# A change to a kernel

A Trainium2 kernel in raw Bass. Each change is traced through the code before it is run; then its result is given, and at the end why.

## The inputs

From the reference program:

~~~python
kernel_name = 'mk_adaln_ffn_d1_seqx_r8_f2ea4c'
~~~

The reference program's inputs, by name, type and shape:

~~~text
x: float32 [32, 32, 256]
itok_B_0_6: int32 [32]
L0_cond_W: float32 [256, 256]
L0_cond_A: float32 [8, 16, 256]
L0_cond_Bm: float32 [8, 256, 16]
L0_cond_scalings: float32 [8]
L0_ffn_w_gate: float32 [8, 256]
L0_ffn_w1: float32 [8, 704, 256]
L0_ffn_w2: float32 [8, 256, 704]
L0_ffn_w3: float32 [8, 704, 256]
~~~

## The kernel

This version passes the check below. Parts that the changes do not touch are left out, as marked.

~~~python
from contextlib import ExitStack
import concourse.bass as bass
from concourse import mybir
P = 128
TOKENS = 1024
DIM = 256
KC = DIM // P
HALF = 512
HALVES = TOKENS // HALF
BATCH, SEQ = 32, 32
ADAPTERS, RANK = 8, 16
EXPERTS = 8
HIDDEN = 704
FULL = HIDDEN // P
TAIL = HIDDEN - FULL * P
TILES = TOKENS // P
PAIRS = EXPERTS // 2
TOP = 2
IN_HALF = TILES // HALVES
ITEM_COLS = 2 * KC * P
TAILS_AT = FULL * ITEM_COLS
DOWN_AT = TAILS_AT + KC * 2 * TAIL
W_COLS = DOWN_AT + FULL * DIM
STACK_AT = W_COLS
HI_COLS = W_COLS + DIM
SLOT_COLS = HI_COLS + W_COLS
RING = 4
RING_SHIFT = 2
PIECES = [slice(0, 2 * ITEM_COLS), slice(2 * ITEM_COLS, DOWN_AT), slice(DOWN_AT, W_COLS)]
HI_PIECES = [PIECES[0], PIECES[1], slice(DOWN_AT, HI_COLS)]
RAW_LOADS = [16, 16, 48]
PK_A = 0
PK_W = PK_A + KC * P
PK_B = PK_W + KC * DIM
PK_G = PK_B + DIM
PK_S = PK_G + KC * EXPERTS
PK_COLS = PK_S + 1
SLOTS = (TOP * TOKENS + EXPERTS * (P - 1)) // P
STEPS = 3
ITEMS = SLOTS * STEPS
WIDTH = [4 * P, 4 * P, 3 * P]
UNITS = [2 * P, 2 * P, P + TAIL]
CHOICES = TOP * TILES
SELECTED = 1
GU_BANKS = 4
HBUFS = 3
WARM_UP = 11
DIRECT = 2
SENT = SLOTS - DIRECT
PER_WORD = 6
WORDS = (SLOTS + 1) // PER_WORD
BITS = 4
GATHERED = 3
EARLY_SENDS = 5
LATE_SLOTS = (1, GATHERED + 1)
FIRST_TILES = 4
LOADED = [(GATHERED + 1, 6), (6, 10), (10, 14), (14, SLOTS)]
SCATTERED = {4: (0, 2), 5: (2, 4), 6: (4, 5), 7: (5, 7)}
PACE = 42
SHARES_AT = ITEMS - 22
SHARE_PARTS = 6
SHARES_BEHIND = 12
STAGED = 1
STAGED_LOW = 3
Q_IN = 128.0
LUT_MIN = -128.0
EXP_POLY = [1.2659316303564871e-11, 9.735014572243017e-09, 6.169693278934574e-06,
            0.0031588352285325527, 1.2130615711212158, 310.5437927246094, 39749.59375]
KEY_OFFSET = 8.0 * (1 - LUT_MIN / 2)
ROUND_SIGNED = 1.5 * 2.0 ** 23
ROUND_POSITIVE = 2.0 ** 23
ALU = mybir.AluOpType
ACT = mybir.ActivationFunctionType
# ... lines 74 to 79 left out
AX_X = mybir.AxisListType.X
def moe_kernel(nc, x_dram, pack_dram, idx_dram, w_dram, wtail_dram, comb_dram, out_dram):
    c_dram = nc.dram_tensor("cond_rows", (TOKENS, DIM), F32, kind="Internal").ap()
    xs_dram = nc.dram_tensor("slot_rows", (SLOTS * P, DIM), F32, kind="Internal").ap()
    y_dram = nc.dram_tensor("expert_rows", (TOP * TOKENS + SLOTS * P, DIM), F32, kind="Internal").ap()
    share_dram = nc.dram_tensor("shares", (P * TOP * TILES, 1), F32, kind="Internal").ap()
    with ExitStack() as ctx:
        def sb(name, shape, dt=F32):
            return ctx.enter_context(nc.sbuf_tensor(name, shape, dt))
        def ps(name):
            return ctx.enter_context(nc.psum_tensor(name, [P, HALF], F32))
        def sem(name):
            return ctx.enter_context(nc.semaphore(name))
        zeros = sb("zeros", [P, P], F32R)
        ident = sb("ident", [P, P])
        before = sb("before", [P, P], F16)
# ... lines 96 to 134 left out
        weight = sb("weight", [P, CHOICES])
# ... lines 136 to 154 left out
        with ExitStack() as early:
            def sb_early(name, shape, dt=F32):
                return early.enter_context(nc.sbuf_tensor(name, shape, dt))
# ... lines 158 to 171 left out
        with ExitStack() as under:
            at_low = ((STAGED_LOW + RING_SHIFT) % RING) * SLOT_COLS + HI_COLS
            under.enter_context(nc.sbuf_tensor("under_raw_low", [P, at_low], F32))
            raw_low = under.enter_context(nc.sbuf_tensor("raw_low", [P, W_COLS], F32))
        w_all = sb("w_all", [P, RING * SLOT_COLS], F32R)
        y_back = rows[:, 0:TOP * TILES, :].rearrange("p (k t) d -> p k t d", k=TOP)
        picks = logits[:, :].rearrange("p (t r) -> p t r", r=P)
        x_back = raw[:, 0:KC * TOKENS].rearrange("p (c t) -> p c t", c=KC)
        out_sb = raw[:, KC * TOKENS:2 * KC * TOKENS].rearrange("p (c t) -> p c t", c=KC)
# ... lines 181 to 187 left out
        gu = [ps(f"gu{i}") for i in range(GU_BANKS)]
# ... lines 189 to 196 left out
        pool_step = sem("pool_step")
# ... lines 198 to 247 left out
        h_hi_ready = sem("h_hi_ready")
        h_lo_ready = sem("h_lo_ready")
        down_done = sem("down_done")
        y_out = sem("y_out")
        scattered = sem("scattered")
        x_back_in = sem("x_back_in")
        y_in = [sem(f"y_in{i}") for i in range(HALVES)]
        y1_scaled = sem("y1_scaled")
        mixed = sem("mixed")
        weight_ready = sem("weight_ready")
        rows_zeroed = sem("rows_zeroed")
        share_out = sem("share_out")
        share_at_ready = sem("share_at_ready")
        share_in = sem("share_in")
        places_ready = sem("places_ready")
        y_hi_ready = sem("y_hi_ready")
        joined = sem("joined")
        out_ready = sem("out_ready")
        out_stored = sem("out_stored")
        def tok_of(h):
            return slice(h * HALF, (h + 1) * HALF)
        def as_f32(ap):
            return ap.bitcast(F32)
        def ring_at(e):
            return ((e + RING_SHIFT) % RING) * SLOT_COLS
        def hi_part(e, cols):
            return w_all[:, ring_at(e) + cols.start:ring_at(e) + cols.stop]
        def lo_part(e, cols):
            return w_all[:, ring_at(e) + HI_COLS + cols.start:ring_at(e) + HI_COLS + cols.stop]
        def stack_part(e, part):
            return w_all[part, ring_at(e) + STACK_AT:ring_at(e) + STACK_AT + DIM]
        def from_raw(e):
            return stage if e == STAGED else raw_low if e == STAGED_LOW else raw
        def raw_tail(e, part=slice(0, P)):
            return raw_low_tail[part, :] if e == STAGED_LOW else from_raw(e)[part, W_COLS:HI_COLS]
        def landed_of(e):
            return stage_in if e == STAGED else raw_low_in if e == STAGED_LOW else raw_in
        def in_raw_before(e):
            return 0 if e == STAGED + 1 else STAGED_LOW - 1 if e == STAGED_LOW + 1 else e - 1
        def turn_of(e):
            return 0 if e in (STAGED, STAGED_LOW) else e - (e > STAGED) - (e > STAGED_LOW)
        def turned_at(s):
            return 2 if s + 1 in LATE_SLOTS else 1
        LOW_HALF = slice(0, TAIL)
        def step_of(i):
            return i // STEPS, i % STEPS
# ... lines 294 to 301 left out
        def _(sp):
            for kc in range(KC):
                sp.dma_start(x[:, kc, 0:HALF], x_dram[:, kc, 0:HALF]).then_inc(x_in[kc], 16)
            sp.dma_start(x[:, :, HALF:], x_dram[:, :, HALF:]).then_inc(x_in[2], 16)
            def raw_weights(e):
                landed = landed_of(e)
                for k, cols in enumerate(PIECES):
                    if turn_of(e) and k < 2:
                        sp.wait_ge(raw_free[k], turn_of(e))
                    elif turn_of(e):
                        sp.wait_ge(w_ready, in_raw_before(e) + 1)
                    if e == STAGED + 1 and k == 1:
                        sp.wait_ge(rows_in[1], 16)
                    sp.dma_start(from_raw(e)[:, cols], w_dram[e, :, cols]).then_inc(landed[k], 16)
                for half in range(2):
                    sp.dma_start(raw_tail(e, slice(half * TAIL, (half + 1) * TAIL)),
                                 wtail_dram[e // 2, (e % 2) * TAIL:(e % 2 + 1) * TAIL, :]).then_inc(landed[2], 16)
            raw_weights(0)
            sp.wait_ge(zeros_ready, 1)
            sp.dma_start(xs_dram[LOADED[0][0] * P:, :].rearrange("(p r) (h d) -> p (r h) d", p=P, h=KC),
                         as_f32(zeros[:, :]).unsqueeze(1).broadcast_to(
                             [P, (SLOTS - LOADED[0][0]) * KC, P])).then_inc(slots_zeroed, 16)
            raw_weights(1)
            raw_weights(2)
            sp.wait_ge(xt_done, 1)
            raw_weights(STAGED_LOW)
            def slot_rows(g):
                first, stop = LOADED[g]
                sp.dma_start(rows[:, first:stop, :],
                             xs_dram[first * P:stop * P, :].rearrange("(s p) d -> p s d", p=P)).then_inc(loaded[g], 16)
            for i in range(2):
                sp.wait_ge(c_sent[i], 16 * TOP * FIRST_TILES)
            slot_rows(0)
            sp.wait_ge(w_ready, STAGED + 1)
            for g in range(1, len(LOADED)):
                slot_rows(g)
            sp.dma_start(y_dram[0:TOP * TOKENS, :].rearrange("(p r) (h d) -> p (r h) d", p=P, h=KC),
                         as_f32(zeros[:, :]).unsqueeze(1).broadcast_to(
                             [P, TOP * TILES * KC, P])).then_inc(rows_zeroed, 16)
            for e in range(4, EXPERTS):
                raw_weights(e)
            sp.wait_ge(w_ready, EXPERTS)
            sp.dma_start(x_back, x_dram[:, :, :]).then_inc(x_back_in, 16)
            sp.wait_ge(scattered, 16 * SENT)
            back = y_dram[0:TOP * TOKENS, :].rearrange("(k h p t) d -> k h p t d", k=TOP, h=HALVES, p=P)
            for h in range(HALVES):
                for k in range(TOP):
                    sp.dma_start(y_back[:, k, h * IN_HALF:(h + 1) * IN_HALF, :], back[k, h]).then_inc(y_in[h], 16)
            for b in range(KC * HALVES):
                sp.wait_ge(out_ready, b + 1)
                h, c = b // KC, b % KC
                sp.dma_start(out_dram[:, c, tok_of(h)], out_sb[:, c, tok_of(h)]).then_inc(out_stored, 16)
            sp.wait_ge(out_stored, 16 * KC * HALVES)
        @block.gpsimd
        def _(pool):
# ... lines 357 to 389 left out
            def gather(s):
                nc.gpsimd.indirect_dma_start(
                    out=rows[:, s, :], out_offset=None, in_=c_dram[:, :],
                    in_offset=bass.IndirectOffsetOnAxis(ap=src_i[:, s:s + 1], axis=0)).then_inc(rows_in[s], 16)
            def low(e, k):
                cols = PIECES[k]
                return nc.gpsimd.tensor_tensor(lo_part(e, cols), from_raw(e)[:, cols], as_f32(hi_part(e, cols)),
                                               ALU.subtract)
            def tail_low(e):
                stack = stack_part(e, LOW_HALF)
                return nc.gpsimd.tensor_tensor(stack, raw_tail(e, LOW_HALF), as_f32(stack), ALU.subtract)
            def send(n):
                t, k = n // TOP, n % TOP
                j = k * TILES + t
                pool.wait_ge(c_out, t // 2 + 1)
                nc.gpsimd.indirect_dma_start(
                    out=xs_dram[:, :], out_offset=bass.IndirectOffsetOnAxis(ap=pos_i[:, j:j + 1], axis=0),
                    in_=c_rows[:, t, :], in_offset=None).then_inc(c_sent[t // FIRST_TILES], 16)
            pool.wait_ge(pos_ready, 1)
            pool.wait_ge(slots_zeroed, 16)
            for n in range(EARLY_SENDS):
                send(n)
            pool.wait_ge(src_ready, 1)
            pool.wait_ge(c_stored, 16 * (TILES // 2))
            for s in range(1, GATHERED + 1):
                gather(s)
            for n in range(EARLY_SENDS, CHOICES):
                send(n)
            def scatter(s):
                pool.wait_ge(dst_ready, 1)
                pool.wait_ge(rows_zeroed, 16)
                pool.wait_ge(y_out, s + 1)
                nc.gpsimd.indirect_dma_start(
                    out=y_dram[:, :], out_offset=bass.IndirectOffsetOnAxis(ap=dst_i[:, s:s + 1], axis=0),
                    in_=rows[:, s, :], in_offset=None).then_inc(scattered, 16)
            def beside_piece(e, k):
                if e in SCATTERED and SCATTERED[e][0] + k < SCATTERED[e][1]:
                    scatter(SCATTERED[e][0] + k)
            pool.wait_ge(w_ready, 2)
            for e in (2, 3):
                for k in range(len(PIECES)):
                    pool.wait_ge(whi_ready, len(PIECES) * e + k + 1)
                    ins = low(e, k)
                    if k < 2 and from_raw(e) is raw:
# ... lines 434 to 436 left out
            for e in range(RING, EXPERTS):
                pool.wait_ge(slots_ready, 1)
                last = nc.gpsimd.value_load(ends_i[0:1, e - RING:e - RING + 1], min_val=1, max_val=SLOTS)
                pool.wait_ge(down_done, last * STEPS)
                pool.sem_inc(ring_free, 1)
                pool.wait_ge(ring_free, e - RING + 1)
                def high(k):
                    pool.wait_ge(raw_in[k], RAW_LOADS[k] * (turn_of(e) + 1))
                    nc.gpsimd.tensor_copy(hi_part(e, HI_PIECES[k]), raw[:, HI_PIECES[k]]).then_inc(whi_step, 1)
                high(0)
                for k in range(len(PIECES)):
                    if k < 2:
                        high(k + 1)
                    steps += 1
                    pool.wait_ge(whi_step, steps)
                    ins = low(e, k)
                    if k < 2:
# ... lines 454 to 457 left out
            nc.gpsimd.iota(tokens, [[HALF, HALVES], [1, IN_HALF], [IN_HALF, P]], base=0, channel_multiplier=0,
                           allow_small_or_imprecise_dtypes=True).then_inc(pool_step, 1)
            for s in range(SCATTERED[EXPERTS - 1][1], SENT):
                pool.wait_ge(hid_done, s + PACE)
                scatter(s)
                if s == SHARES_BEHIND:
                    pool.wait_ge(share_at_ready, 1)
                    pool.wait_ge(share_out, 16 * TOP)
                    for l in range(DIRECT):
                        nc.gpsimd.indirect_dma_start(
                            out=share[:, l:l + 1], out_offset=None, in_=share_dram[:, :],
                            in_offset=bass.IndirectOffsetOnAxis(ap=share_at[:, l:l + 1], axis=0)).then_inc(share_in, 16)
            pool.wait_ge(pool_step, 4)
            for l in range(DIRECT):
                nc.gpsimd.tensor_scalar(hot_out[:, l, :], tokens, place[:, l:l + 1], None,
                                        ALU.is_equal).then_inc(places_ready, 1)
        @block.scalar
        def _(act):
            act.dma_start(pack[:, 0:PK_W], pack_dram[:, 0:PK_W]).then_inc(pack_a_in, 16)
            act.dma_start(pack[:, PK_W:], pack_dram[:, PK_W:]).then_inc(pack_in, 16)
            act.dma_start(idx[:, :], idx_dram[:, :]).then_inc(idx_in, 16)
            nc.scalar.preload_act_table(ACT.Silu)
            def copy(out, in_):
                return nc.scalar.activation(out, in_, ACT.Copy)
            def expert_hi(e, k):
                act.wait_ge(landed_of(e)[k], RAW_LOADS[k] * (turn_of(e) + 1))
                if k == 2 and e == STAGED_LOW:
                    copy(hi_part(e, PIECES[k]), from_raw(e)[:, PIECES[k]])
                    copy(stack_part(e, slice(0, P)), raw_tail(e)).then_inc(whi_ready, 1)
                else:
                    copy(hi_part(e, HI_PIECES[k]), from_raw(e)[:, HI_PIECES[k]]).then_inc(whi_ready, 1)
            def c_copy(b):
                act.wait_ge(c_done, b + 1)
                copy(c_rows[:, 2 * b:2 * b + 2, :].rearrange("p t d -> p (t d)"), gu[b][:, :]).then_inc(c_out, 1)
                act.wait_ge(c_out, b + 1)
                h, at = 2 * b // IN_HALF, 2 * b % IN_HALF
                act.dma_start(c_dram.rearrange("(h p t) d -> p h t d", h=HALVES, p=P)[:, h, at:at + 2, :],
                              c_rows[:, 2 * b:2 * b + 2, :]).then_inc(c_stored, 16)
# ... lines 496 to 504 left out
            act.wait_ge(turned, 2)
            copy(b_t[:, :, :].rearrange("p a b -> p (a b)"), gu[3][:, 0:DIM]).then_inc(turned_out, 1)
            act.wait_ge(xa_masked, 1)
            copy(xa_hi[0][:, :], xa[0][:, :]).then_inc(xa_hi_ready, 1)
# ... lines 509 to 516 left out
            for h in range(HALVES):
                act.wait_ge(logits_made, h + 1)
                copy(logits[:, tok_of(h)], logits_at[h]).then_inc(logits_out, 1)
            expert_hi(0, 1)
            c_copy(0)
# ... lines 522 to 528 left out
            def silu(i):
                s, j = step_of(i)
                act.wait_ge(gu_done, i + 1)
                bank = gu[i % GU_BANKS]
                if j < 2:
                    nc.scalar.activation(sg[i % 2][:, :].rearrange("p (a b) -> p a b", b=P),
                                         bank[:, :].rearrange("p (a k b) -> p a k b", k=2, b=P)[:, :, 0, :],
                                         ACT.Silu).then_inc(silu_done, 1)
                else:
                    nc.scalar.activation(sg[i % 2][:, 0:P], bank[:, 0:P], ACT.Silu)
                    nc.scalar.activation(sg[i % 2][:, P:P + TAIL], bank[:, 2 * P:2 * P + TAIL],
                                         ACT.Silu).then_inc(silu_done, 1)
            def slot_hi(s):
                act.wait_ge(xt_done, s + 1)
                copy(xs_hi[s % 2][:, :], xt[:, 0:DIM]).then_inc(xs_hi_ready, 1)
            def hidden_hi(i):
                act.wait_ge(ht_done, i + 1)
                copy(h_hi[i % HBUFS][:, :], ht[i % 2][:, 0:2 * P]).then_inc(h_hi_ready, 1)
            def scale_first(b):
                act.wait_ge(y_in[2 * b // IN_HALF], 16 * TOP)
                for t in (2 * b, 2 * b + 1):
                    nc.scalar.activation(y_back[:, 0, t, :], y_back[:, 0, t, :], ACT.Copy,
                                         scale=weight[:, t:t + 1]).then_inc(y1_scaled, 1)
            def direct_hi(s):
                act.wait_ge(down_done, STEPS * (s + 1))
                act.wait_ge(share_in, 16 * DIRECT)
                nc.scalar.activation(y_hi[:, s - SENT, :], ya[:, 0:DIM], ACT.Copy,
                                     scale=share[:, s - SENT:s - SENT + 1]).then_inc(y_hi_ready, 1)
            slot_hi(0)
            for i in range(ITEMS + 1):
                s, j = step_of(i)
                if i < ITEMS:
                    silu(i)
                if j == turned_at(s) and s + 1 < SLOTS:
                    slot_hi(s + 1)
                if i == ITEMS:
                    scale_first(0)
                    scale_first(1)
                if i >= 1:
                    hidden_hi(i - 1)
                if 3 <= i < 6:
                    expert_hi(2, i - 3)
                if 6 <= i < 9:
                    if i > 6:
                        act.wait_ge(c_sent[i - 7], 16 * TOP * FIRST_TILES)
                    expert_hi(3, i - 6)
                if i == SHARES_AT + SHARE_PARTS:
                    act.wait_ge(weight_ready, 1)
                    for k in range(TOP):
                        act.dma_start(share_dram[k * TOKENS:(k + 1) * TOKENS, :].rearrange(
                            "(h p t) o -> p h (t o)", h=HALVES, p=P),
                            weight[:, k * TILES:(k + 1) * TILES].rearrange("p (h t) -> p h t", h=HALVES)
                        ).then_inc(share_out, 16)
                if j == 1 and SENT <= s - 1:
                    direct_hi(s - 1)
            scale_first(2)
            direct_hi(SLOTS - 1)
            scale_first(3)
        @block.vector
        def _(dve):
            steps = [0]
            def chain(ins):
                steps[0] += 1
                ins.then_inc(dve_step, 1)
                dve.wait_ge(dve_step, steps[0])
            def beside(ins):
                steps[0] += 1
                ins.then_inc(dve_step, 1)
            def pk_lo_part(cols, count):
                dve.wait_ge(pk_hi_ready, count)
                nc.vector.tensor_tensor(pk_lo[:, cols], pack[:, cols], as_f32(pk_hi[:, cols]),
                                        ALU.subtract).then_inc(pk_lo_ready, 1)
            def x_lo_part(kc, tok, count):
                dve.wait_ge(x_hi_ready, count)
                nc.vector.tensor_tensor(x_lo[:, kc, tok], x[:, kc, tok], as_f32(x_hi[:, kc, tok]),
                                        ALU.subtract).then_inc(x_lo_ready, 1)
            nb = HALF // SEQ
            def mask_part(h):
                dve.wait_ge(xa_done, h + 1)
                nc.vector.tensor_tensor(
                    xa[h][:, :].rearrange("p (b s) -> p b s", s=SEQ),
                    ht[h][:, :].rearrange("p (b s) -> p b s", s=SEQ),
                    adapter_mask[:, h * nb:(h + 1) * nb].unsqueeze(2).broadcast_to([P, nb, SEQ]),
                    ALU.mult).then_inc(xa_masked, 1)
            def xa_lo_part(h):
                dve.wait_ge(xa_hi_ready, h + 1)
                nc.vector.tensor_tensor(xa_lo[h][:, :], xa[h][:, :], as_f32(xa_hi[h][:, :]),
                                        ALU.subtract).then_inc(xa_lo_ready, 1)
            def first_lo(half):
                cols = slice(half * ITEM_COLS, (half + 1) * ITEM_COLS)
                dve.wait_ge(whi_ready, 1)
                return nc.vector.tensor_tensor(lo_part(0, cols), raw[:, cols], as_f32(hi_part(0, cols)), ALU.subtract)
            pk_lo_part(slice(0, PK_W), 1)
            for kc in range(KC):
                x_lo_part(kc, slice(0, HALF), kc + 1)
            dve.wait_ge(consts_ready, 1)
            chain(nc.vector.tensor_scalar(adapter_i[:, :], adapter_i[:, :], 4, None, ALU.arith_shift_right))
            beside(nc.vector.tensor_copy(adapter_f[:, :], adapter_i[:, :]))
            dve.wait_ge(idx_in, 16)
            chain(nc.vector.tensor_copy(idx_f[:, :], idx[:, :]))
            dve.wait_ge(pack_in, 16)
            chain(nc.vector.tensor_scalar(adapter_mask[:, :], idx_f[:, :], adapter_f[:, :],
                                          pack[:, PK_S:PK_S + 1], ALU.is_equal, ALU.mult))
            mask_part(0)
            x_lo_part(slice(0, KC), slice(HALF, TOKENS), KC + 1)
            xa_lo_part(0)
            dve.wait_ge(g_hi_ready, 1)
            nc.vector.tensor_tensor(g_both[:, :, EXPERTS:2 * EXPERTS], g_at.rearrange("p (c e) -> p c e", e=EXPERTS),
                                    as_f32(g_both[:, :, 0:EXPERTS]), ALU.subtract).then_inc(g_lo_ready, 1)
# ... lines 638 to 642 left out
            def full(i):
                return rt[:, i, :]
            def by_tile(ap):
                return ap.rearrange("p (t e) -> p t e", e=EXPERTS)
            def spread(i):
                return rs[:, i, :].unsqueeze(2).broadcast_to([P, TILES, EXPERTS])
# ... lines 649 to 714 left out
            def tokens_of_rows():
                dve.wait_ge(src_done, 1)
                chain(nc.vector.tensor_copy(code[:, :], ht[1][:, 0:SLOTS + 1]))
                chain(nc.vector.tensor_scalar(second[:, :], code[:, :], TOKENS + 0.5, float(TOKENS),
                                              ALU.is_gt, ALU.mult))
                chain(nc.vector.scalar_tensor_tensor(token[:, :], code[:, :], 1.0, second[:, :],
                                                     ALU.max, ALU.subtract))
                nc.vector.tensor_scalar(src_i[:, :], token[:, :], 1.0, None, ALU.subtract).then_inc(src_ready, 1)
            def destinations():
                chain(nc.vector.scalar_tensor_tensor(spare[:, :], code[:, :], 0.0, spare_row[:, :],
                                                     ALU.is_equal, ALU.mult))
                nc.vector.scalar_tensor_tensor(dst_i[:, :], code[:, :], 1.0, spare[:, :],
                                               ALU.subtract, ALU.add).then_inc(dst_ready, 1)
                last = slice(SENT, SLOTS)
                beside(nc.vector.scalar_tensor_tensor(place[:, :], code[:, last], 1.0, second[:, last],
                                                      ALU.subtract, ALU.subtract))
                nc.vector.tensor_scalar(share_at[:, :], code[:, last], 1.0, 1.0,
                                        ALU.max, ALU.subtract).then_inc(share_at_ready, 1)
            def expert_lo(e, k):
                cols = PIECES[k]
                dve.wait_ge(whi_ready, len(PIECES) * e + k + 1)
                return nc.vector.tensor_tensor(lo_part(e, cols), from_raw(e)[:, cols], as_f32(hi_part(e, cols)),
                                               ALU.subtract)
            parts = [slice(0, 512), slice(512, 1024), slice(1024, 1536), slice(1536, 2048), slice(2048, DOWN_AT)]
            def second_lo(n):
                dve.wait_ge(whi_ready, len(PIECES) * STAGED + (1 if n < 2 else 2))
                return nc.vector.tensor_tensor(lo_part(STAGED, parts[n]), stage[:, parts[n]],
                                               as_f32(hi_part(STAGED, parts[n])), ALU.subtract)
            def expert_tail_lo(e):
                stack = stack_part(e, LOW_HALF)
                return nc.vector.tensor_tensor(stack, raw_tail(e, LOW_HALF), as_f32(stack), ALU.subtract)
            def slot_lo(s):
                dve.wait_ge(xs_hi_ready, s + 1)
                nc.vector.tensor_tensor(xs_lo[s % 2][:, :], xt[:, 0:DIM],
                                        as_f32(xs_hi[s % 2][:, :]), ALU.subtract).then_inc(xs_lo_ready, 1)
            def hidden(i):
                s, j = step_of(i)
                dve.wait_ge(silu_done, i + 1)
                bank = gu[i % GU_BANKS]
                if j < 2:
                    nc.vector.tensor_tensor(hid[i % HBUFS][:, :].rearrange("p (a b) -> p a b", b=P),
                                            bank[:, :].rearrange("p (a k b) -> p a k b", k=2, b=P)[:, :, 1, :],
                                            sg[i % 2][:, :].rearrange("p (a b) -> p a b", b=P),
                                            ALU.mult).then_inc(hid_done, 1)
                else:
                    nc.vector.tensor_tensor(hid[i % HBUFS][:, 0:P], bank[:, P:2 * P], sg[i % 2][:, 0:P], ALU.mult)
                    nc.vector.tensor_tensor(
                        hid[i % HBUFS][:, P:2 * P].rearrange("p (a b) -> p a b", b=TAIL),
                        bank[:, 2 * P + TAIL:3 * P].unsqueeze(1).broadcast_to([P, 2, TAIL]),
                        sg[i % 2][:, P:P + TAIL].unsqueeze(1).broadcast_to([P, 2, TAIL]),
                        ALU.mult).then_inc(hid_done, 1)
            def hidden_lo(i):
                dve.wait_ge(h_hi_ready, i + 1)
                nc.vector.tensor_tensor(h_lo[i % HBUFS][:, :], ht[i % 2][:, 0:2 * P], as_f32(h_hi[i % HBUFS][:, :]),
                                        ALU.subtract).then_inc(h_lo_ready, 1)
            def slot_out(s):
                if s < SENT:
                    dve.wait_ge(down_done, STEPS * (s + 1))
                    nc.vector.tensor_copy(rows[:, s, :], ya[:, 0:DIM]).then_inc(y_out, 1)
                else:
                    dve.wait_ge(y_hi_ready, s - SENT + 1)
                    nc.vector.scalar_tensor_tensor(y_lo[:, s - SENT, :], ya[:, 0:DIM],
                                                   share[:, s - SENT:s - SENT + 1], as_f32(y_hi[:, s - SENT, :]),
                                                   ALU.mult, ALU.subtract).then_inc(y_out, 1)
            def mix(b):
                for t in (2 * b, 2 * b + 1):
                    dve.wait_ge(y1_scaled, t + 1)
                    nc.vector.scalar_tensor_tensor(y_back[:, 1, t, :], y_back[:, 1, t, :],
                                                   weight[:, TILES + t:TILES + t + 1], y_back[:, 0, t, :],
                                                   ALU.mult, ALU.add).then_inc(mixed, 1)
            def weights_of_choices(part):
                by_choice = weight[:, :].rearrange("p (k t) -> p k t", t=TILES)
                if part == 0:
                    chain(nc.vector.tensor_scalar(full(poly), full(z), EXP_POLY[0], None, ALU.mult))
                    for c in EXP_POLY[1:3]:
                        chain(nc.vector.scalar_tensor_tensor(full(poly), full(poly), c, full(z), ALU.add, ALU.mult))
                if part == 1:
                    for c in EXP_POLY[3:-1]:
                        chain(nc.vector.scalar_tensor_tensor(full(poly), full(poly), c, full(z), ALU.add, ALU.mult))
                if part == 2:
                    chain(nc.vector.tensor_scalar(full(poly), full(poly), EXP_POLY[-1], -0.5, ALU.add, ALU.add))
                    chain(nc.vector.tensor_scalar(full(poly), full(poly), ROUND_POSITIVE, ROUND_POSITIVE,
                                                  ALU.add, ALU.subtract))
                    chain(nc.vector.tensor_reduce(rs[:, total, :], by_tile(full(poly)), AX_X, ALU.add))
                if part == 3:
                    chain(nc.vector.tensor_scalar(rs[:, total, :], rs[:, total, :], 1.0, None, ALU.max))
                    beside(nc.vector.reciprocal(rs[:, most, :], rs[:, total, :]))
                    chain(nc.vector.tensor_tensor(masked[:, :, :], mask[:, :, :],
                                                  full(poly).unsqueeze(1).broadcast_to([P, TOP, TILES * EXPERTS]),
                                                  ALU.mult))
                if part == 4:
                    chain(nc.vector.tensor_reduce(weight[:, :],
                                                  masked[:, :, :].rearrange("p k (t e) -> p (k t) e", e=EXPERTS),
                                                  AX_X, ALU.add))
                    chain(nc.vector.tensor_tensor(by_choice, by_choice,
                                                  rs[:, most, :].unsqueeze(1).broadcast_to([P, TOP, TILES]),
                                                  ALU.mult))
                    chain(nc.vector.tensor_tensor(weight_sum[:, :], weight[:, 0:TILES], weight[:, TILES:], ALU.add))
                if part == 5:
                    chain(nc.vector.reciprocal(rs[:, total, :], weight_sum[:, :]))
                    nc.vector.tensor_tensor(by_choice, by_choice,
                                            rs[:, total, :].unsqueeze(1).broadcast_to([P, TOP, TILES]),
                                            ALU.mult).then_inc(weight_ready, 1)
            expert_lo(0, 1).then_inc(raw_free[1], 1)
            expert_lo(0, 2)
# ... lines 820 to 823 left out
            for i in range(ITEMS + 2):
                s, j = step_of(i)
                if i < ITEMS:
                    hidden(i)
                if i == 0:
                    second_lo(1).then_inc(second_ready, 1)
                if i == 5:
                    destinations()
                if j == turned_at(s) and s + 1 < SLOTS:
                    slot_lo(s + 1)
                if i == ITEMS:
                    dve.wait_ge(weight_ready, 1)
                    mix(0)
                    mix(1)
                if 1 <= i <= ITEMS:
                    hidden_lo(i - 1)
                if i == 1:
                    second_lo(2)
                if i == 2:
                    second_lo(3)
                    second_lo(4).then_inc(second_ready, 1)
                if i == 3:
                    expert_lo(1, 2)
                    expert_tail_lo(1).then_inc(w_ready, 1)
                if i >= 4 and j == 1:
                    slot_out(s - 1)
                if SHARES_AT <= i < SHARES_AT + SHARE_PARTS:
                    weights_of_choices(i - SHARES_AT)
                if i == ITEMS:
                    mix(2)
            mix(3)
            dve.wait_ge(x_back_in, 16)
            for b in range(KC * HALVES):
                h, c = b // KC, b % KC
                dve.wait_ge(joined, b + 1)
                nc.vector.tensor_tensor(out_sb[:, c, tok_of(h)], gu[b][:, :], x_back[:, c, tok_of(h)],
                                        ALU.add).then_inc(out_ready, 1)
        @block.tensor
        def _(pe):
            wide_zeros = zeros[:, :].unsqueeze(1).broadcast_to([P, HALF // P, P])
            pe.wait_ge(zeros_ready, 1)
            for _ in range(WARM_UP):
                nc.tensor.matmul(ya[:, :], zeros[:, :], wide_zeros, start=True, stop=True)
            def small(at, width, kc_step, kc):
                cols = slice(at + kc * kc_step, at + kc * kc_step + width)
                return pk_hi[:, cols], pk_lo[:, cols]
# ... lines 870 to 880 left out
            def adapters_lo(h):
                tok = tok_of(h)
                for kc in range(KC):
                    pe.wait_ge(x_lo_ready, kc + 1 if h == 0 else KC + 1)
                    last = nc.tensor.matmul(ht[h][:, :], small(PK_A, P, P, kc)[0], x_lo[:, kc, tok],
                                            start=False, stop=kc == KC - 1)
                last.then_inc(xa_done, 1)
# ... lines 888 to 909 left out
            def base(t):
                tok = slice(t * P, (t + 1) * P)
                for kc in range(KC):
                    w_h, w_l = small(PK_W, DIM, DIM, kc)
                    for n, (v, w) in enumerate(((x_hi, w_h), (x_hi, w_l), (x_lo, w_h))):
                        nc.tensor.matmul(c_bank[t], v[:, kc, tok], w, start=t % 2 == 0 and kc == n == 0, stop=False,
                                         skip_group_check=True)
            def low_rank(t):
                h, at = t // (TILES // HALVES), t % (TILES // HALVES)
                tok = slice(at * P, (at + 1) * P)
                w_h, w_l = small(PK_B, DIM, 0, 0)
                nc.tensor.matmul(c_bank[t], xa_hi[h][:, tok], w_h, start=False, stop=False, skip_group_check=True)
                nc.tensor.matmul(c_bank[t], xa_hi[h][:, tok], w_l, start=False, stop=False, skip_group_check=True)
                return nc.tensor.matmul(c_bank[t], xa_lo[h][:, tok], w_h, start=False, stop=t % 2 == 1,
                                        skip_group_check=True)
            def logits_of_x(h):
                for kc in range(KC):
                    for n, v in enumerate((x_hi, x_lo)):
                        nc.tensor.matmul(logits_at[h], g_both[:, kc, :], v[:, kc, tok_of(h)],
                                         start=kc == n == 0, stop=False)
            def logits_of_xa(h):
                nc.tensor.matmul(logits_at[h], g_both[:, KC, :], xa_hi[h][:, :], start=False, stop=False)
                return nc.tensor.matmul(logits_at[h], g_both[:, KC, :], xa_lo[h][:, :], start=False, stop=True)
            def turn_logits(h):
                pe.wait_ge(logits_out, h + 1)
                for t in range(h * TILES // HALVES, (h + 1) * TILES // HALVES):
                    last = nc.tensor.transpose(turned_logits[:, 2 * EXPERTS * t:2 * EXPERTS * (t + 1)],
                                               logits[0:2 * EXPERTS, t * P:(t + 1) * P],
                                               ident[0:2 * EXPERTS, 0:2 * EXPERTS])
                return last
# ... lines 940 to 953 left out
            def conditioned(b):
                for t in (2 * b, 2 * b + 1):
                    base(t)
                for t in (2 * b, 2 * b + 1):
                    last = low_rank(t)
                last.then_inc(c_done, 1)
# ... lines 960 to 989 left out
            def turn_slot(s):
                if s <= GATHERED:
                    pe.wait_ge(rows_in[s], 16)
                for g, (first, _) in enumerate(LOADED):
                    if s == first:
                        pe.wait_ge(loaded[g], 16)
                for kc in range(KC):
                    last = nc.tensor.transpose(xt[:, kc * P:(kc + 1) * P], rows[:, s, kc * P:(kc + 1) * P], ident[:, :])
                last.then_inc(xt_done, 1)
            def moving(at, offset, count):
                cols = w_all[:, bass.ds(at + offset, count * 2 * P)]
                return cols.rearrange("p (a b) -> p a b", b=2 * P)[:, :, 0:P]
            def gate_up(i, at):
                s, j = step_of(i)
                if j == 0:
                    pe.wait_ge(xs_hi_ready, s + 1)
                if i < GU_BANKS:
                    pe.wait_ge(c_out, i + 1)
                out = gu[i % GU_BANKS][:, 0:WIDTH[j]]
                n = WIDTH[j] // P
                first = j * 2 * ITEM_COLS
                stay_hi, stay_lo = xs_hi[s % 2], xs_lo[s % 2]
                for kc in range(KC):
                    for part in (HI_COLS, 0):
                        nc.tensor.matmul(out, stay_hi[:, kc * P:(kc + 1) * P], moving(at, part + first + kc * P, n),
                                         start=kc == 0 and part == HI_COLS, stop=False)
                if j == 1 and (s == 0 or (s + 1) % PER_WORD == 0) and s + 1 < SLOTS:
                    word[(s + 1) // PER_WORD] = load_word((s + 1) // PER_WORD)
                if j == 2 and s + 1 < SLOTS:
                    at_of[s + 1] = slot_code(s + 1)
                if j == 0:
                    pe.wait_ge(xs_lo_ready, s + 1)
                for kc in range(KC):
                    last = nc.tensor.matmul(out, stay_lo[:, kc * P:(kc + 1) * P], moving(at, first + kc * P, n),
                                            start=False, stop=kc == KC - 1)
                last.then_inc(gu_done, 1)
            def turn_hidden(i):
                pe.wait_ge(hid_done, i + 1)
                for q in range(2):
                    last = nc.tensor.transpose(ht[i % 2][:, q * P:(q + 1) * P], hid[i % HBUFS][:, q * P:(q + 1) * P],
                                               ident[:, :])
                last.then_inc(ht_done, 1)
            def down(i, at):
                s, j = step_of(i)
                pe.wait_ge(h_lo_ready, i + 1)
                if s and j == 0:
                    pe.wait_ge(y_out, s)
                out = ya[:, 0:DIM]
                for q in range(2):
                    stay_hi = h_hi[i % HBUFS][:, q * P:(q + 1) * P]
                    stay_lo = h_lo[i % HBUFS][:, q * P:(q + 1) * P]
                    if j == 2 and q == 1:
                        w_stack = w_all[:, bass.ds(at + STACK_AT, DIM)]
                        nc.tensor.matmul(out, stay_hi, w_stack, start=False, stop=False)
                        last = nc.tensor.matmul(out, stay_lo, w_stack, start=False, stop=True)
                    else:
                        cols = DOWN_AT + (2 * j + q) * DIM
                        w_h = w_all[:, bass.ds(at + cols, DIM)]
                        w_l = w_all[:, bass.ds(at + HI_COLS + cols, DIM)]
                        nc.tensor.matmul(out, stay_hi, w_l, start=j == q == 0, stop=False)
                        nc.tensor.matmul(out, stay_hi, w_h, start=False, stop=False)
                        last = nc.tensor.matmul(out, stay_lo, w_h, start=False, stop=False)
                last.then_inc(down_done, 1)
            def load_word(w):
                if w == 0:
                    pe.wait_ge(slots_ready, 1)
                return nc.tensor.value_load(words[0:1, w:w + 1], min_val=0, max_val=(1 << (BITS * PER_WORD)) - 1)
            def slot_code(s):
                code = pe.snap((word[s // PER_WORD] >> (BITS * (s % PER_WORD))) & ((1 << BITS) - 1))
                return code, pe.snap(((code + (RING_SHIFT - 1)) & (RING - 1)) * SLOT_COLS)
            def join_part(b, l, part, first=False, last=False):
                h, c = b // KC, b % KC
                return nc.tensor.matmul(gu[b][:, :], part[:, l, c * P:(c + 1) * P], hot_out[:, l, tok_of(h)],
                                        start=first, stop=last, skip_group_check=True)
            def join(b, l, first=False):
                join_part(b, l, y_hi, first=first)
                join_part(b, l, y_lo)
            def turn_sent(t):
                pe.wait_ge(mixed, t + 1)
                for c in range(KC):
                    b = t // (TILES // HALVES) * KC + c
                    at = t % (TILES // HALVES) * P
                    last = nc.tensor.matmul(gu[b][:, at:at + P], y_back[:, 1, t, c * P:(c + 1) * P], ident[:, :],
                                            is_transpose=True, start=False, stop=False, skip_group_check=True)
                    if t == TILES - 1:
                        last.then_inc(joined, 1)
            word = {}
            at_of = {0: (1, ring_at(0))}
            for i in range(ITEMS + 2):
                s, j = step_of(i)
                if i < ITEMS:
                    if i < 2:
                        pe.wait_ge(raw_free[i], 1)
                    if 0 <= i - STEPS < 2:
                        pe.wait_ge(second_ready, i - STEPS + 1)
                    gate_up(i, at_of[s][1])
                if j == turned_at(s) and s + 1 < SLOTS:
                    turn_slot(s + 1)
                if i == ITEMS:
                    pe.wait_ge(places_ready, DIRECT)
                    pe.wait_ge(y_out, SENT + 1)
                    for b in range(1, KC * HALVES):
                        join(b, 0, first=True)
                if 1 <= i <= ITEMS:
                    turn_hidden(i - 1)
                if j == 2 and 0 < s < SLOTS - 1:
                    pe.wait_ge(w_ready, at_of[s + 1][0])
                if i == ITEMS + 1:
                    join(0, 0, first=True)
                if i >= 2:
                    if i == 2:
                        pe.wait_ge(w_ready, 1)
                    if i == 2 + STEPS:
                        pe.wait_ge(w_ready, STAGED + 1)
                    down(i - 2, at_of[(i - 2) // STEPS][1])
            for t in range(TILES // HALVES):
                turn_sent(t)
            pe.wait_ge(y_hi_ready, DIRECT)
            for b in range(KC):
                join_part(b, DIRECT - 1, y_hi)
            pe.wait_ge(y_out, SLOTS)
            for b in range(KC):
                join_part(b, DIRECT - 1, y_lo, last=True).then_inc(joined, 1)
            for b in range(KC, KC * HALVES):
                join_part(b, DIRECT - 1, y_hi)
                join_part(b, DIRECT - 1, y_lo)
            for t in range(TILES // HALVES, TILES):
                turn_sent(t)
def kernel(**inputs):
    import numpy as np
    import concourse.bacc as bacc
    from concourse.bass_utils import run_bass_kernel_spmd
    def chunked(a):
        return a.reshape(KC, P, *a.shape[1:]).swapaxes(0, 1)
    x = np.asarray(inputs["x"]).reshape(TOKENS, DIM)
    scal = np.repeat(np.asarray(inputs["L0_cond_scalings"]), RANK).reshape(P, 1)
    pack = np.concatenate([
        chunked(np.asarray(inputs["L0_cond_A"]).reshape(ADAPTERS * RANK, DIM).T).reshape(P, KC * P),
        chunked(np.asarray(inputs["L0_cond_W"]).T).reshape(P, KC * DIM),
        np.asarray(inputs["L0_cond_Bm"]).transpose(0, 2, 1).reshape(ADAPTERS * RANK, DIM),
        chunked(np.asarray(inputs["L0_ffn_w_gate"]).T).reshape(P, KC * EXPERTS),
        scal], axis=1)
    w1, w2, w3 = (np.asarray(inputs[f"L0_ffn_w{i}"]) for i in (1, 2, 3))
    body = FULL * P
    gate, up = w1.transpose(0, 2, 1), w3.transpose(0, 2, 1)
    full = np.stack([gate[:, :, :body], up[:, :, :body]])
    full = full.reshape(2, EXPERTS, KC, P, FULL, P).transpose(1, 3, 4, 0, 2, 5).reshape(EXPERTS, P, TAILS_AT)
    tails = np.concatenate([gate[:, :, body:], up[:, :, body:]], axis=2)
    tails = tails.reshape(EXPERTS, KC, P, 2 * TAIL).transpose(0, 2, 1, 3).reshape(EXPERTS, P, KC * 2 * TAIL)
    dn = w2.transpose(0, 2, 1)
    dn_full = dn[:, :body].reshape(EXPERTS, FULL, P, DIM).transpose(0, 2, 1, 3).reshape(EXPERTS, P, FULL * DIM)
    arrays = {
        "x_t": chunked(x.T),
        "small_weights": pack,
        "adapter_of_batch": np.broadcast_to(np.asarray(inputs["itok_B_0_6"]), (P, BATCH)),
        "expert_weights": np.concatenate([full, tails, dn_full], axis=2),
        "tail_down_weights": dn[:, body:].reshape(PAIRS, P, DIM),
    }
    arrays = {k: np.ascontiguousarray(v) for k, v in arrays.items()}
    nc = bacc.Bacc("TRN2", target_bir_lowering=False, num_devices=1)
    args = [nc.dram_tensor(k, v.shape, mybir.dt.from_np(v.dtype), kind="ExternalInput").ap()
            for k, v in arrays.items()]
    comb_dram = nc.dram_tensor("combine_t", (EXPERTS, TOKENS), F32, kind="Internal").ap()
    out = nc.dram_tensor("out_t", (P, KC, TOKENS), F32, kind="ExternalOutput").ap()
    moe_kernel(nc, *args, comb_dram, out)
    got = run_bass_kernel_spmd(nc, [arrays], core_ids=[0]).results[0]["out_t"]
    return got.transpose(1, 0, 2).reshape(DIM, TOKENS).T.reshape(BATCH, SEQ, DIM)
~~~

## The check

Each version is built for the chip and then run in the instruction-level simulator with its race detector on. The run must end, and the outputs must be finite and agree with the reference within bounds. A version can fail by a data race, a semaphore race, a deadlock, NaN or inf, wrong values, a read of memory that it has not written, or a refusal by the build. The simulator fills memory that was never written with NaN and refuses most reads of bytes that still belong to an earlier tile. The race detector takes semaphore waits and drains, with what follows from them, as order. Queue order serves between TensorE's matmuls and transposes, except in the row-tile case below; on another engine it does not order a compute instruction's write after an earlier compute instruction's read, whatever the distance. It also counts as data races, when nothing orders them, two engines on one PSUM bank and 32-partition quadrant, reads included; two matmuls from different row tiles of one tiling mode into one bank and quadrant; and two Pool instructions in which different Q7 cores both read or both write the same 16 partitions, the cores being counted from each operand's start partition. A wait on an engine's compute instruction covers its earlier compute instructions. Most reads of SBUF or PSUM bytes last written under another tensor's name are refused, padding included.

## Change 1, to the kernel above

~~~diff
--- before.py
+++ after.py
@@ -60,6 +60,7 @@
 SHARES_AT = ITEMS - 22
 SHARE_PARTS = 6
 SHARES_BEHIND = 12
+POOL_MIXES = (IN_HALF + 1, IN_HALF + 3)
 STAGED = 1
 STAGED_LOW = 3
 Q_IN = 128.0
@@ -254,6 +255,7 @@
         y_in = [sem(f"y_in{i}") for i in range(HALVES)]
         y1_scaled = sem("y1_scaled")
         mixed = sem("mixed")
+        pool_mixed = sem("pool_mixed")
         weight_ready = sem("weight_ready")
         rows_zeroed = sem("rows_zeroed")
         share_out = sem("share_out")
@@ -471,6 +473,16 @@
             for l in range(DIRECT):
                 nc.gpsimd.tensor_scalar(hot_out[:, l, :], tokens, place[:, l:l + 1], None,
                                         ALU.is_equal).then_inc(places_ready, 1)
+            pool.wait_ge(weight_ready, 1)
+            pool.wait_ge(y_in[1], 16 * TOP)
+            for t in POOL_MIXES:
+                nc.gpsimd.tensor_scalar(y_back[:, 1, t, :], y_back[:, 1, t, :], weight[:, TILES + t:TILES + t + 1],
+                                        None, ALU.mult).then_inc(pool_step, 1)
+            for n, t in enumerate(POOL_MIXES):
+                pool.wait_ge(pool_step, 5 + n)
+                pool.wait_ge(y1_scaled, t + 1)
+                nc.gpsimd.tensor_tensor(y_back[:, 1, t, :], y_back[:, 1, t, :], y_back[:, 0, t, :],
+                                        ALU.add).then_inc(pool_mixed, 1)
         @block.scalar
         def _(act):
             act.dma_start(pack[:, 0:PK_W], pack_dram[:, 0:PK_W]).then_inc(pack_a_in, 16)
@@ -561,11 +573,11 @@
                     silu(i)
                 if j == turned_at(s) and s + 1 < SLOTS:
                     slot_hi(s + 1)
+                if i >= 1:
+                    hidden_hi(i - 1)
                 if i == ITEMS:
                     scale_first(0)
                     scale_first(1)
-                if i >= 1:
-                    hidden_hi(i - 1)
                 if 3 <= i < 6:
                     expert_hi(2, i - 3)
                 if 6 <= i < 9:
@@ -581,8 +593,8 @@
                         ).then_inc(share_out, 16)
                 if j == 1 and SENT <= s - 1:
                     direct_hi(s - 1)
+            direct_hi(SLOTS - 1)
             scale_first(2)
-            direct_hi(SLOTS - 1)
             scale_first(3)
         @block.vector
         def _(dve):
@@ -776,12 +788,16 @@
                     nc.vector.scalar_tensor_tensor(y_lo[:, s - SENT, :], ya[:, 0:DIM],
                                                    share[:, s - SENT:s - SENT + 1], as_f32(y_hi[:, s - SENT, :]),
                                                    ALU.mult, ALU.subtract).then_inc(y_out, 1)
-            def mix(b):
-                for t in (2 * b, 2 * b + 1):
-                    dve.wait_ge(y1_scaled, t + 1)
-                    nc.vector.scalar_tensor_tensor(y_back[:, 1, t, :], y_back[:, 1, t, :],
-                                                   weight[:, TILES + t:TILES + t + 1], y_back[:, 0, t, :],
-                                                   ALU.mult, ALU.add).then_inc(mixed, 1)
+            def mix(t):
+                dve.wait_ge(y1_scaled, t + 1)
+                nc.vector.scalar_tensor_tensor(y_back[:, 1, t, :], y_back[:, 1, t, :],
+                                               weight[:, TILES + t:TILES + t + 1], y_back[:, 0, t, :],
+                                               ALU.mult, ALU.add).then_inc(mixed, 1)
+            def add_x(b):
+                h, c = b // KC, b % KC
+                dve.wait_ge(joined, b + 1)
+                nc.vector.tensor_tensor(out_sb[:, c, tok_of(h)], gu[b][:, :], x_back[:, c, tok_of(h)],
+                                        ALU.add).then_inc(out_ready, 1)
             def weights_of_choices(part):
                 by_choice = weight[:, :].rearrange("p (k t) -> p k t", t=TILES)
                 if part == 0:
@@ -831,12 +847,12 @@
                     destinations()
                 if j == turned_at(s) and s + 1 < SLOTS:
                     slot_lo(s + 1)
+                if 1 <= i <= ITEMS:
+                    hidden_lo(i - 1)
                 if i == ITEMS:
                     dve.wait_ge(weight_ready, 1)
-                    mix(0)
-                    mix(1)
-                if 1 <= i <= ITEMS:
-                    hidden_lo(i - 1)
+                    for t in range(IN_HALF):
+                        mix(t)
                 if i == 1:
                     second_lo(2)
                 if i == 2:
@@ -849,15 +865,12 @@
                     slot_out(s - 1)
                 if SHARES_AT <= i < SHARES_AT + SHARE_PARTS:
                     weights_of_choices(i - SHARES_AT)
-                if i == ITEMS:
-                    mix(2)
-            mix(3)
             dve.wait_ge(x_back_in, 16)
-            for b in range(KC * HALVES):
-                h, c = b // KC, b % KC
-                dve.wait_ge(joined, b + 1)
-                nc.vector.tensor_tensor(out_sb[:, c, tok_of(h)], gu[b][:, :], x_back[:, c, tok_of(h)],
-                                        ALU.add).then_inc(out_ready, 1)
+            mix(IN_HALF)
+            add_x(0)
+            mix(IN_HALF + 2)
+            for b in range(1, KC * HALVES):
+                add_x(b)
         @block.tensor
         def _(pe):
             wide_zeros = zeros[:, :].unsqueeze(1).broadcast_to([P, HALF // P, P])
@@ -1064,15 +1077,11 @@
             def join(b, l, first=False):
                 join_part(b, l, y_hi, first=first)
                 join_part(b, l, y_lo)
-            def turn_sent(t):
-                pe.wait_ge(mixed, t + 1)
-                for c in range(KC):
-                    b = t // (TILES // HALVES) * KC + c
-                    at = t % (TILES // HALVES) * P
-                    last = nc.tensor.matmul(gu[b][:, at:at + P], y_back[:, 1, t, c * P:(c + 1) * P], ident[:, :],
-                                            is_transpose=True, start=False, stop=False, skip_group_check=True)
-                    if t == TILES - 1:
-                        last.then_inc(joined, 1)
+            def turn_sent(t, c):
+                b = t // IN_HALF * KC + c
+                at = t % IN_HALF * P
+                return nc.tensor.matmul(gu[b][:, at:at + P], y_back[:, 1, t, c * P:(c + 1) * P], ident[:, :],
+                                        is_transpose=True, start=False, stop=False, skip_group_check=True)
             word = {}
             at_of = {0: (1, ring_at(0))}
             for i in range(ITEMS + 2):
@@ -1085,16 +1094,13 @@
                     gate_up(i, at_of[s][1])
                 if j == turned_at(s) and s + 1 < SLOTS:
                     turn_slot(s + 1)
-                if i == ITEMS:
-                    pe.wait_ge(places_ready, DIRECT)
-                    pe.wait_ge(y_out, SENT + 1)
-                    for b in range(1, KC * HALVES):
-                        join(b, 0, first=True)
                 if 1 <= i <= ITEMS:
                     turn_hidden(i - 1)
                 if j == 2 and 0 < s < SLOTS - 1:
                     pe.wait_ge(w_ready, at_of[s + 1][0])
                 if i == ITEMS + 1:
+                    pe.wait_ge(places_ready, DIRECT)
+                    pe.wait_ge(y_out, SENT + 1)
                     join(0, 0, first=True)
                 if i >= 2:
                     if i == 2:
@@ -1102,8 +1108,12 @@
                     if i == 2 + STEPS:
                         pe.wait_ge(w_ready, STAGED + 1)
                     down(i - 2, at_of[(i - 2) // STEPS][1])
-            for t in range(TILES // HALVES):
-                turn_sent(t)
+            for b in range(1, KC * HALVES):
+                join(b, 0, first=True)
+            for t in range(IN_HALF):
+                pe.wait_ge(mixed, t + 1)
+                for c in range(KC):
+                    turn_sent(t, c)
             pe.wait_ge(y_hi_ready, DIRECT)
             for b in range(KC):
                 join_part(b, DIRECT - 1, y_hi)
@@ -1113,8 +1123,12 @@
             for b in range(KC, KC * HALVES):
                 join_part(b, DIRECT - 1, y_hi)
                 join_part(b, DIRECT - 1, y_lo)
-            for t in range(TILES // HALVES, TILES):
-                turn_sent(t)
+            pe.wait_ge(mixed, TILES - len(POOL_MIXES))
+            pe.wait_ge(pool_mixed, len(POOL_MIXES))
+            for c in range(KC):
+                for t in range(IN_HALF, TILES):
+                    last = turn_sent(t, c)
+                last.then_inc(joined, 1)
 def kernel(**inputs):
     import numpy as np
     import concourse.bacc as bacc
~~~

### Trace

1. Diff, hunk by hunk.
 - `POOL_MIXES = (IN_HALF + 1, IN_HALF + 3)` is (5, 7). A semaphore `pool_mixed` is added.
 - Pool gains two `tensor_scalar` and two `tensor_tensor` on `y_back[:, 1, t, :]` for t = 5, 7, with `pool_step`, `y1_scaled`, `y_in[1]` and `weight_ready` waits.
 - Scalar: `hidden_hi(i - 1)` goes before `scale_first(0)`/`(1)`, and `direct_hi(SLOTS - 1)` before `scale_first(2)`.
 - Vector: `mix` takes a tile; `add_x(b)` is split out; tiles 0-3 run at i = 69 after `hidden_lo(68)`; `mix(4)`, `add_x(0)`, `mix(6)`, `add_x(1..3)` come at the end.
 - Tensor: `turn_sent(t, c)` loses its wait and increment; the joins into `gu[1..3]` move behind the loop; the `places_ready` and `y_out` waits move to i = 70; the last transposes are ordered by c.

2. Numbers. `SLOTS` = 3064 // 128 = 23, `ITEMS` = 69, `SENT` = 21, `TILES` = 8, `IN_HALF` = 4. Tensor and Vector loops run i = 0..70, Scalar 0..69. i = 67 is (22, 1), i = 69 is (23, 0), i = 70 is (23, 1).

3. Pool's new operands. `y_back` is `rows[:, 0:16, :]`, so tiles 5 and 7 with k = 1 are row slots 13 and 15. `rows` and `weight` are in SBUF, so no PSUM reaches Pool. The `tensor_scalar` form matches the existing `hot_out` one: a [P, 1] scalar, `None`, one op. All operands start at partition 0, so each Q7 core stays on its own 16 partitions.

4. Who wrote slots 13 and 15 before Pool reads them? SP waits `sp.wait_ge(scattered, 16 * SENT)`, then loads `y_back` with two DMAs per half into `y_in[h]`. Pool waits `y_in[1], 16 * TOP` = 32, the full count of both. Earlier scatter reads of these slots are behind SP's `scattered` wait. `weight` gets its last write from part 5, which increments `weight_ready`, and Pool waits for it.

5. Are Pool's multiply and add ordered? The race detector takes semaphore waits and drains as order, not Pool's queue, so a wait or an explicit drain is needed. `pool.wait_ge(pool_step, 5 + n)` follows `wait_ge(pool_step, 4)`, which already guards the iota's output. If the iota is the fourth increment, the multiplies make 5 and 6. The earlier increments are in left-out lines; the printed wait of 4 right after the iota, needed for `tokens`, fits exactly four. Add 0 then follows multiply 0, add 1 multiply 1.

6. The adds read `y_back[:, 0, t, :]`, scaled in place on Scalar with one `y1_scaled` each. Scalar does t = 0..7 in ascending order, so waits for 6 and 8 match t = 5 and 7. Vector's waits for 5 and 7 match t = 4 and 6. No tile has two mixers: Vector has 0-3, 4, 6; Pool has 5, 7.

7. Counts. `mixed` ends at 4 + 1 + 1 = 6, and the Tensor engine waits `TILES - len(POOL_MIXES)` = 6. `pool_mixed` ends at 2 and is waited at 2. For t = 0..3 the waits are `mixed` 1..4, in Vector's order. `joined`: `gu[0]` gives 1, `gu[1]` 2, then c = 0 (`gu[2]`) 3 and c = 1 (`gu[3]`) 4, each on the last t = 7 transpose. `add_x(b)` waits b + 1, so each read meets its own bank finished.

8. Was a wait lost by moving joins? At i = 70 the Tensor engine waits `places_ready` 2 and `y_out` 22 before `join(0, 0, first=True)`. The later joins sit behind these in the same queue. `y_out` 22 comes from `slot_out(21)` at Vector's i = 67, which had waited `y_hi_ready` 1; both `y_hi` and `y_lo` of l = 0 are covered. `hot_out` is covered by `places_ready`.

9. Can a join overwrite a `gu` bank still being read? Items 65, 66, 67, 68 use `gu[1]`, `gu[2]`, `gu[3]`, `gu[0]`. `turn_hidden(68)` at i = 69 waits `hid_done` 69, and `hidden(68)` waited `silu_done` 69, so every reader is finished before any join.

10. Accumulation per bank: the l = 0 join's `start` is first in each bank, then transposes and l = 1 joins without it. For `gu[1]` the join loop precedes `turn_sent(0, 1)`; for `gu[2]` and `gu[3]` it precedes everything. These transposes are fp32; the PSUM page of the Trainium skill limits never-accumulating transposes to 1- and 2-byte elements. Each bank keeps one `start`, so no partial sum is dropped.

11. Deadlock around the tail? Scalar i = 69: `hidden_hi(68)` needs `ht_done` 69, from Tensor i = 69. Vector's `hidden_lo(68)` follows, giving `h_lo_ready` 69 for `down(68)` at i = 70. `scale_first(0)` and `(1)` need only `y_in[0]`, hence scatters up to slot 20, whose `y_out` 21 comes at Vector i = 64. Vector's `mix(0..3)` needs those two only. `direct_hi(22)` needs `down_done` 69, which needs `places_ready`; Pool issues that before its new waits. `slot_out(22)` then runs at Vector i = 70.

12. Is there a cycle between `add_x(0)` and `mix(6)`? `joined` 1 needs `mixed` 4, `y_hi_ready` 2 and `y_out` 23, all from instructions before `add_x(0)`. `mix(4)` needs `scale_first(2)`, after `direct_hi(22)`. The final Tensor wait needs `mix(6)` and Pool's adds; `mix(6)` stands before `add_x(1)`, and `joined` 2 is earlier than that Tensor wait. Pool needs `y1_scaled` 8 only from Scalar. Nothing waits in a ring.

13. PSUM sharing. After `joined` 1 the Tensor engine writes only `gu[1..3]`, each a full 2 KiB bank, while Vector reads `gu[0]`. `direct_hi(22)` reads `ya` after the last down matmul; `slot_out(22)` reads it after `y_hi_ready` 2. No bank has two engines at once.

14. `out_sb` and `x_back`: every `add_x` remains behind `dve.wait_ge(x_back_in, 16)`, which stands on SP's `w_ready` 8 wait. Moving `add_x(0)` ahead of `mix(6)` touches `raw`, not `rows`, so the overlap is nil.

15. Weighing: nothing found. The riskiest new access is the Tensor engine's read of slots 13 and 15 after Pool's in-place pair; `pool.wait_ge(pool_step, 5 + n)` and `pe.wait_ge(pool_mixed, len(POOL_MIXES))` close it. The remaining doubt is the unseen earlier `pool_step` count. The forecast is a pass.

Verdict before the run: it passes the check (chance of passing: 90 in 100).

### Result

The version passed the check. It also gave the right result on a Trainium2 chip.

## Why change 1 passed

A near version failed with a semaphore race:

~~~text
SemaphoreRace: Pool (I-535) increments semaphore 181:mixed from 5 to 6 and is not ordered after PE (I-6254)'s wait for it >= 1, which can be met by DVE (I-1537) (incremented it to 1) and also by this update: on hardware the wait may pass after either.
~~~

From that version to this one:

~~~diff
--- before.py
+++ after.py
@@ -256,4 +256,5 @@
         y1_scaled = sem("y1_scaled")
         mixed = sem("mixed")
+        pool_mixed = sem("pool_mixed")
         weight_ready = sem("weight_ready")
         rows_zeroed = sem("rows_zeroed")
@@ -482,5 +483,5 @@
                 pool.wait_ge(y1_scaled, t + 1)
                 nc.gpsimd.tensor_tensor(y_back[:, 1, t, :], y_back[:, 1, t, :], y_back[:, 0, t, :],
-                                        ALU.add).then_inc(mixed, 1)
+                                        ALU.add).then_inc(pool_mixed, 1)
         @block.scalar
         def _(act):
@@ -1123,5 +1124,6 @@
                 join_part(b, DIRECT - 1, y_hi)
                 join_part(b, DIRECT - 1, y_lo)
-            pe.wait_ge(mixed, TILES)
+            pe.wait_ge(mixed, TILES - len(POOL_MIXES))
+            pe.wait_ge(pool_mixed, len(POOL_MIXES))
             for c in range(KC):
                 for t in range(IN_HALF, TILES):
~~~

The easiest place to break was the hand-off of mixed tiles to the Tensor engine, since two engines now produce them. Early on that engine waits `pe.wait_ge(mixed, t + 1)` for t = 0..3, meaning "Vector has mixed tile t". That meaning holds only while every increment of `mixed` by another engine is ordered after the wait or after the increments that it counts. Pool's adds therefore end in `.then_inc(pool_mixed, 1)`, and the last half waits for `TILES - len(POOL_MIXES)` = 6 on `mixed` and 2 on `pool_mixed`.

In the near version Pool's adds incremented `mixed` and the last wait was `pe.wait_ge(mixed, TILES)`. The total of 8 was right. But Pool's adds wait only on `pool_step`, `y1_scaled` and their inputs, so nothing orders them after the Tensor engine's wait for 1, or after Vector's increment that it counts. The message names exactly this: Pool's I-535 taking `mixed` from 5 to 6, against PE's I-6254, which DVE's I-1537 or Pool could meet. A Pool count could stand in for tile 0, and a transpose could read it unmixed. That order on a chip is not run.

The rule is stated by the message: a wait must not be one that unordered increments of different engines can meet in more than one way.

The trace in hindsight. The forecast was right. Step 7 decided it: `mixed` totals 6, `pool_mixed` totals 2, and the waits for `mixed` 1..4 are matched to tiles 0..3 "in Vector's order". It leaves unsaid that this order needs Pool, whose adds are ordered neither after those waits nor after the increments they count, to have its own semaphore, the lack of which is the fault of the near version; step 15 does name the `pool_mixed` wait. Step 5 inferred from the printed wait of 4, which stands after the scatter loop that follows the iota, that the iota is the fourth `pool_step` increment, the earlier ones being in left-out lines; the clean run supports that inference. Step 14 rests on the left-out allocations of `raw` and `rows`; the run reports no clash. The chip run also gave the right result.

To carry over. When part of one engine's work moves to another engine, check every intermediate wait on the semaphore that both would increment, not only its final total: unless the second engine's increments are ordered after those waits or after the increments that they count, give the second engine its own semaphore and wait for both.
